# A change to a kernel

A Trainium2 kernel in Tile for eight cores. Each change is traced through the code before it is run; then its result is given, and at the end why.

## The inputs

From the reference program:

~~~python
kernel_name = 'mk_prb_d1_jaxref_r8_4e994b'
_drawn_inputs = setup_float32
def setup_float32(seed: int=0):
    np.random.seed(seed)
    _w = jnp.asarray
    def _L0_attn_setup():
        import jax, jax.numpy as jnp
        import numpy as np
        DIM = 128
        HEADS = 16
        HEAD_DIM = DIM // HEADS
        def get_rope_matrix(seq_len: int, dim: int) -> jnp.ndarray:
            half = dim // 2
            inv_freq = 1.0 / 10000.0 ** (jnp.arange(half, dtype=jnp.float32) / half)
            sinusoid = jnp.arange(seq_len, dtype=jnp.float32)[:, None] * inv_freq[None, :]
            return jnp.concatenate([jnp.cos(sinusoid), jnp.sin(sinusoid)], axis=-1)
        key = jax.random.key(0)
        ks = jax.random.split(key, 6)
        B, T, D = (2, 256, DIM)
        scale = 1.0 / np.sqrt(D)
        return {'x': jax.random.normal(ks[0], (B, T, D), dtype=jnp.float32), 'Wq': jax.random.normal(ks[1], (D, D), dtype=jnp.float32) * scale, 'Wk': jax.random.normal(ks[2], (D, D), dtype=jnp.float32) * scale, 'Wv': jax.random.normal(ks[3], (D, D), dtype=jnp.float32) * scale, 'Wo': jax.random.normal(ks[4], (D, D), dtype=jnp.float32) * scale, 'bo': jax.random.normal(ks[5], (D,), dtype=jnp.float32) * 0.01}
    _L0_attn_in = _L0_attn_setup()
    def _L0_ffn_setup():
        import jax, jax.numpy as jnp
        import numpy as np
        NUM_GEMMS = 8
        HIDDEN = 128
        INTER = 512
        key = jax.random.key(0)
        k_x, k_w1, k_b1, k_w2, k_b2 = jax.random.split(key, 5)
        x = jax.random.normal(k_x, (8, 256, HIDDEN), dtype=jnp.float32)
        s1 = 1.0 / np.sqrt(HIDDEN)
        s2 = 1.0 / np.sqrt(INTER)
        W1 = jax.random.uniform(k_w1, (NUM_GEMMS, INTER, HIDDEN), jnp.float32, -s1, s1)
        b1 = jax.random.uniform(k_b1, (NUM_GEMMS, INTER), jnp.float32, -s1, s1)
        W2 = jax.random.uniform(k_w2, (NUM_GEMMS, HIDDEN, INTER), jnp.float32, -s2, s2)
        b2 = jax.random.uniform(k_b2, (NUM_GEMMS, HIDDEN), jnp.float32, -s2, s2)
        return {'x': x, 'W1': W1, 'b1': b1, 'W2': W2, 'b2': b2}
    _L0_ffn_in = _L0_ffn_setup()
    _d = {'L0_attn_x': _L0_attn_in['x'], 'L0_attn_Wq': _L0_attn_in['Wq'], 'L0_attn_Wk': _L0_attn_in['Wk'], 'L0_attn_Wv': _L0_attn_in['Wv'], 'L0_attn_Wo': _L0_attn_in['Wo'], 'L0_attn_bo': _L0_attn_in['bo'], 'L0_ffn_W1': _L0_ffn_in['W1'], 'L0_ffn_b1': _L0_ffn_in['b1'], 'L0_ffn_W2': _L0_ffn_in['W2'], 'L0_ffn_b2': _L0_ffn_in['b2']}
    _x0 = _d['L0_attn_x']
    _d['L0_attn_x'] = jax.random.normal(jax.random.fold_in(jax.random.key(0), 1), (8, 512, 128), dtype=_x0.dtype)
    del _x0
    return _d
def setup_float32(seed=0):
    import zlib
    import numpy as np
    out = dict(_drawn_inputs(seed))
    spreads = {}
    factors = {'L0_attn_bo': 64.0,
     'L0_ffn_W1': 5.414,
     'L0_ffn_b1': 8.0,
     'L0_ffn_W2': 5.129,
     'L0_ffn_b2': 64.0}
    for name, (base, spread) in spreads.items():
        noise = np.random.default_rng([zlib.crc32(name.encode()), seed]).standard_normal(out[name].shape)
        drawn = base * np.exp(spread * noise) if base else spread * noise
        out[name] = jnp.asarray(drawn.astype(out[name].dtype))
    for name, factor in factors.items():
        out[name] = (out[name] * factor).astype(out[name].dtype)
    return out
def setup_inputs():
    return {k: jnp.asarray(v).astype(jnp.bfloat16) for k, v in setup_float32(0).items()}
~~~

## The kernel

This version passes the check below.

~~~python
import numpy as np
import concourse.bass as bass
import concourse.tile as tile
from concourse import mybir
from concourse.libnrt import ArmIdentity
from concourse.kernels.custom_comms.operand import get_peer_info
ALL = ("core_a", "core_b", "hbm")
T, D, H, HD, C = 512, 128, 16, 8, 4
EPS = 1e-5
BLOCKS = ((0, 256), (256, 128), (384, 128))
GROUP = list(range(8))
def input_shard_spec():
    return {
        "L0_attn_x": (ALL, None, None),
        "L0_ffn_W1": (ALL, None, None),
        "L0_ffn_b1": (ALL, None),
        "L0_ffn_W2": (ALL, None, None),
        "L0_ffn_b2": (ALL, None),
    }
def _rope_gram():
    import ml_dtypes
    half = HD // 2
    inv = (1.0 / 10000.0 ** (np.arange(half, dtype=np.float32) / half)).astype(np.float32)
    ang = np.arange(T, dtype=np.float32)[:, None] * inv[None, :]
    r = np.concatenate([np.cos(ang), np.sin(ang)], axis=-1).astype(np.float64)
    g = np.kron(np.eye(H), r.T @ r)
    hi = g.astype(ml_dtypes.bfloat16)
    lo = (g - hi.astype(np.float64)).astype(ml_dtypes.bfloat16)
    return np.concatenate([hi, lo], axis=1)
def _ident():
    import ml_dtypes
    return np.eye(128).astype(ml_dtypes.bfloat16)
def _send_to_rank0(tc, cc, sem, every, y):
    pa_of = {ArmIdentity(k, n=128).logical: ArmIdentity(k, n=128).pa for k in range(128)}
    for arm in tc.SwitchCoreId([mybir.EngineType.Pool], n=128):
        rank = arm.logical % 8
        root = arm.logical - rank
        if rank:
            to = get_peer_info(arm.pa, pa_of[root])
            cc.remote_dma(
                every[:, rank - 1], y, remote_sem=sem, pid=to.peer_pid, routing_id=to.peer_routing_id,
                dma_engine_mask=to.peer_dma_mask,
            )
        else:
            cc.wait_entry_barrier(synchronizes=[every[:]])
            inc = sum(bin(get_peer_info(pa_of[root + r], arm.pa).peer_dma_mask).count("1") for r in range(1, 8))
            cc.wait_inc(sem, inc, acquire=[every[:]])
def kernel(tc, ins, outs):
    nc = tc.nc
    bf, f32 = mybir.dt.bfloat16, mybir.dt.float32
    ACT = mybir.ActivationFunctionType
    ALU = mybir.AluOpType
    ET = mybir.EngineType
    x = ins["L0_attn_x"][0, :, :].rearrange("(p c) d -> p c d", c=C)
    out = outs[0]
    gram = nc.inline_tensor(_rope_gram(), name="rope_gram")
    eye = nc.inline_tensor(_ident(), name="eye")
    scale = 1.0 / float(np.sqrt(np.float32(HD)))
    with tc.sbuf_pool(name="sb", bufs=1) as sb, tc.psum_pool(name="ps", bufs=3) as ps, tc.psum_pool(
        name="b0", bufs=1
    ) as pb0, tc.psum_pool(name="b1", bufs=1) as pb1:
        every = [sb.tile([128, 7, n // 128 * D], bf, name=f"every{i}") for i, (_, n) in enumerate(BLOCKS)]
        for e in every:
            nc.gpsimd.memset(e[:], 0.0)
        x_sb = sb.tile([128, C, D], bf, name="x_sb")
        ident = sb.tile([128, 128], bf, name="ident")
        wqkv = sb.tile([128, 3, D], bf, name="wqkv")
        gr = sb.tile([128, 2, D], bf, name="gr")
        wo = sb.tile([128, D], bf, name="wo")
        w1 = sb.tile([128, 4, D], bf, name="w1")
        w2 = sb.tile([128, 512], bf, name="w2")
        b1 = sb.tile([128, 4], bf, name="b1")
        brow = sb.tile([1, 2, D], bf, name="brow")
        nc.sync.dma_start(out=x_sb[:, 0:2], in_=x[:, 0:2])
        nc.scalar.dma_start(out=ident[:], in_=eye[:, :])
        nc.sync.dma_start(out=x_sb[:, 2:4], in_=x[:, 2:4])
        nc.scalar.dma_start(out=wqkv[:, 0, :], in_=ins["L0_attn_Wk"][:, :])
        nc.sync.dma_start(out=wqkv[:, 1, :], in_=ins["L0_attn_Wq"][:, :])
        nc.scalar.preload_act_table_set("natural_log_exp_and_others")
        nc.sync.dma_start(out=wqkv[:, 2, :], in_=ins["L0_attn_Wv"][:, :])
        nc.sync.dma_start(out=w2[:], in_=ins["L0_ffn_W2"][0, :, :])
        nc.sync.dma_start(out=w1[:], in_=ins["L0_ffn_W1"][0, :, :].rearrange("(c p) h -> p c h", p=128))
        nc.sync.dma_start(out=gr[:], in_=gram[:, :].rearrange("p (t d) -> p t d", t=2))
        nc.sync.dma_start(out=wo[:], in_=ins["L0_attn_Wo"][:, :])
        with nc.allow_non_contiguous_dma(reason="512 bias values, once"):
            nc.gpsimd.dma_start(out=b1[:], in_=ins["L0_ffn_b1"][0, :].rearrange("(c p) -> p c", p=128))
        nc.gpsimd.dma_start(out=brow[:, 0, :], in_=ins["L0_ffn_b2"][:, :])
        nc.gpsimd.dma_start(out=brow[:, 1, :], in_=ins["L0_attn_bo"][:].rearrange("(o d) -> o d", o=1))
        vpad = sb.tile([128, C, 4, 4, 4, HD], bf, name="vpad")
        onesp = sb.tile([128, 4, 4, HD], bf, name="onesp")
        onesrow = sb.tile([1, 128], bf, name="onesrow")
        epst = sb.tile([128, 1], f32, name="epst")
        mask = sb.tile([128, 4], f32, name="mask")
        xn = sb.tile([128, C, D], bf, name="xn")
        st = sb.tile([128, C, 6], f32, name="st")
        mv = sb.tile([128, C, 2], f32, name="mv")
        lnv = sb.tile([128, C], f32, name="lnv")
        rstd = sb.tile([128, C], f32, name="rstd")
        xnT = sb.tile([128, T], bf, name="xnT")
        kT = sb.tile([128, T], bf, name="kT")
        qm = sb.tile([128, 4, T], bf, name="qm")
        wo2 = sb.tile([128, D], bf, name="wo2")
        wf = sb.tile([128, D], bf, name="wf")
        bias = sb.tile([1, D], bf, name="bias")
        w2T = sb.tile([128, 4, D], bf, name="w2T")
        base = sb.tile([128, C, D], f32, name="base")
        with tc.collective(
            replica_groups=[GROUP], shared_outs=[e[:] for e in every], sems=len(BLOCKS)
        ) as cc, tc.manual_schedule(engines={ET.PE, ET.Activation, ET.DVE}):
            nc.vector.memset(epst[:], EPS)
            nc.vector.memset(onesrow[:], 1.0)
            nc.vector.memset(onesp[:], 0.0)
            for s in range(4):
                nc.vector.memset(onesp[:, s, s, :], 1.0)
            nc.vector.memset(vpad[:], 0.0)
            def stats(hf):
                for c in (2 * hf, 2 * hf + 1):
                    nc.vector.bn_stats(out=st[:, c, :], in_=x_sb[:, c, :])
                for c in (2 * hf, 2 * hf + 1):
                    nc.vector.bn_aggr(out=mv[:, c, :], in_=st[:, c, :])
                cs = slice(2 * hf, 2 * hf + 2)
                nc.scalar.activation(lnv[:, cs], mv[:, cs, 1], ACT.Ln, bias=epst[:])
                nc.scalar.activation(rstd[:, cs], lnv[:, cs], ACT.Exp, scale=-0.5)
            def norm(hf):
                for c in (2 * hf, 2 * hf + 1):
                    nc.vector.tensor_scalar(
                        out=xn[:, c, :], in0=x_sb[:, c, :], scalar1=mv[:, c, 0:1], scalar2=rstd[:, c : c + 1],
                        op0=ALU.subtract, op1=ALU.mult,
                    )
            def transp(hf):
                xnT_ps = pb1.tile([128, 256], bf, tag="b1", name="xnT_ps")
                for i in range(2):
                    nc.tensor.transpose(xnT_ps[:, i * 128 : (i + 1) * 128], xn[:, 2 * hf + i, :], ident[:])
                return xnT_ps
            def hs(hf):
                return slice(hf * 256, hf * 256 + 256)
            def projqk(pool, tag, hf):
                qk = pool.tile([128, 2, 256], f32, tag=tag, name="qk_ps")
                for i in range(2):
                    nc.tensor.matmul(qk[:, i, :], wqkv[:, i, :], xnT[:, hs(hf)], start=True, stop=True)
                return qk
            def mask_q(qk, hf, s):
                nc.vector.tensor_scalar(
                    out=qm[:, s, hs(hf)], in0=qk[:, 1, :], scalar1=mask[:, s : s + 1], scalar2=None, op0=ALU.mult
                )
            def projv(hf):
                v_ps = pb1.tile([128, 2, 4, 4, HD], f32, tag="b1", name="v_ps")
                for i in range(2):
                    c = 2 * hf + i
                    nc.tensor.matmul(
                        v_ps[:, i].rearrange("p j s d -> p (j s d)"), xnT[:, c * 128 : (c + 1) * 128],
                        wqkv[:, 2, :], start=True, stop=True,
                    )
                return v_ps
            def put_v(v_ps, hf):
                for s in range(4):
                    nc.vector.tensor_copy(vpad[:, 2 * hf : 2 * hf + 2, :, s, s, :], v_ps[:, :, :, s, :])
            stats(0)
            nc.vector.tensor_reduce(
                out=mask[:], in_=ident[:].rearrange("p (j s d) -> p s j d", j=4, s=4),
                axis=mybir.AxisListType.XY, op=ALU.add,
            )
            norm(0)
            xa = transp(0)
            nc.scalar.copy(xnT[:, 0:256], xa[:])
            qk0 = projqk(pb0, "b0", 0)
            nc.scalar.copy(kT[:, 0:256], qk0[:, 0, :])
            mask_q(qk0, 0, 0)
            v0 = projv(0)
            def step_masks0():
                for s in range(1, 4):
                    mask_q(qk0, 0, s)
                put_v(v0, 0)
            def step_stats1():
                stats(1)
                norm(1)
            def step_x1():
                xb = transp(1)
                nc.vector.tensor_copy(xnT[:, 256:512], xb[:])
            def step_qk1():
                qk1 = projqk(pb1, "b1", 1)
                nc.vector.tensor_copy(kT[:, 256:512], qk1[:, 0, :])
                for s in range(4):
                    mask_q(qk1, 1, s)
            def step_v1():
                put_v(projv(1), 1)
            def step_w2():
                w2T_ps = pb1.tile([128, 4, D], bf, tag="b1", name="w2T_ps")
                for c in range(4):
                    nc.tensor.transpose(w2T_ps[:, c, :], w2[:, c * 128 : (c + 1) * 128], ident[:])
                nc.vector.tensor_copy(w2T[:], w2T_ps[:])
            def step_fold():
                fold = pb1.tile([128, 3, D], f32, tag="b1", name="fold")
                nc.tensor.matmul(fold[:, 0, :], gr[:, 0, :], wo[:], start=True, stop=False)
                nc.tensor.matmul(fold[:, 0, :], gr[:, 1, :], wo[:], start=False, stop=True)
                for c in range(4):
                    nc.tensor.matmul(fold[:, 1, :], w1[:, c, :], w2T[:, c, :], start=(c == 0), stop=(c == 3))
                for c in range(4):
                    nc.tensor.matmul(fold[0:1, 2, :], b1[:, c : c + 1], w2T[:, c, :], start=(c == 0), stop=False)
                for i in range(2):
                    nc.tensor.matmul(fold[0:1, 2, :], onesrow[:, 0:1], brow[:, i, :], start=False, stop=(i == 1))
                nc.vector.tensor_copy(wo2[:], fold[:, 0, :])
                nc.vector.tensor_copy(wf[:], fold[:, 1, :])
                nc.vector.tensor_copy(bias[:], fold[0:1, 2, :])
            def step_ffn():
                f_ps = pb1.tile([128, C, D], f32, tag="b1", name="f_ps")
                for c in range(C):
                    nc.tensor.matmul(f_ps[:, c, :], xnT[:, c * 128 : (c + 1) * 128], wf[:], start=True, stop=False)
                    nc.tensor.matmul(f_ps[:, c, :], onesrow[:], bias[:], start=False, stop=True)
                nc.vector.tensor_tensor(out=base[:], in0=f_ps[:], in1=x_sb[:], op=ALU.add)
            groups = []
            for b, (n0, n) in enumerate(BLOCKS):
                cw = 2 * 256 // n // 1
                for c0 in range(0, C, cw):
                    for s in range(4):
                        groups.append((b, s, list(range(c0, c0 + cw)), c0 == 0 and s == 0, c0 + cw == C and s == 3))
            accs = {}
            def scores(g):
                b, s, cs, _, _ = g
                n0, n = BLOCKS[b]
                tiles = []
                for jp in range(2):
                    tiles.append(ps.tile([128, 2, len(cs), n], f32, tag="s", name="sps"))
                for jp in range(2):
                    for i, c in enumerate(cs):
                        for jj in range(2):
                            j = 2 * jp + jj
                            nc.tensor.matmul(
                                tiles[jp][:, jj, i, :],
                                kT[32 * j : 32 * j + 32, c * 128 : (c + 1) * 128],
                                qm[32 * j : 32 * j + 32, s, n0 : n0 + n],
                                start=True, stop=True, tile_position=(32 * j, 0),
                            )
                pts = []
                for jp in range(2):
                    pt = sb.tile([128, 2, len(cs), n], bf, tag="pt", bufs=6, name="pt")
                    nc.scalar.activation(pt[:], tiles[jp][:], ACT.Exp, scale=scale)
                    pts.append(pt)
                return pts
            def pv(g, pts):
                b, s, cs, first, last = g
                n = BLOCKS[b][1]
                if b not in accs:
                    pool, tag = (pb0, "b0") if b % 2 == 0 else (pb1, "b1")
                    accs[b] = pool.tile([128, 2, n], f32, tag=tag, name="acc")
                acc = accs[b]
                for i, c in enumerate(cs):
                    for kind in range(2):
                        for j in range(4):
                            lhsT = vpad[:, c, j, s] if kind == 0 else onesp[:, s]
                            nc.tensor.matmul(
                                acc[32 * j : 32 * j + 32, kind, :],
                                lhsT.rearrange("p q d -> p (q d)"),
                                pts[j // 2][:, j % 2, i, :],
                                start=first and i == 0 and kind == 0,
                                stop=last and i == len(cs) - 1,
                                skip_group_check=True,
                                tile_position=(0, 32 * j),
                            )
            def epilogue(b):
                n0, n = BLOCKS[b]
                k = n // 128
                acc = accs[b]
                rt = sb.tile([128, n], f32, tag=f"rt{b}", name="rt")
                onT = sb.tile([128, n], bf, tag=f"onT{b}", name="onT")
                if b == len(BLOCKS) - 1:
                    lt = sb.tile([128, n], f32, tag="lt", name="lt")
                    nc.scalar.activation(lt[:], acc[:, 1, :], ACT.Ln)
                    nc.scalar.activation(rt[:], lt[:], ACT.Exp, scale=-1.0)
                else:
                    nc.vector.reciprocal(rt[:], acc[:, 1, :])
                nc.vector.tensor_tensor(out=onT[:], in0=acc[:, 0, :], in1=rt[:], op=ALU.mult)
                yp = acc[:, 1, :].rearrange("p (c d) -> p c d", c=k)
                y = sb.tile([128, k, D], bf, tag=f"y{b}", name="y")
                def rest():
                    for c in range(k):
                        nc.tensor.matmul(
                            yp[:, c, :], onT[:, c * 128 : (c + 1) * 128], wo2[:], start=True, stop=True,
                            skip_group_check=True,
                        )
                    c0 = n0 // 128
                    nc.vector.tensor_tensor(out=y[:], in0=yp, in1=base[:, c0 : c0 + k, :], op=ALU.add)
                    yf = y[:].rearrange("p c d -> p (c d)")
                    _send_to_rank0(tc, cc, cc.sems[b], every[b], yf)
                    dst = out[:, :, :].rearrange("r (p c) d -> p r (c d)", c=C)[:, :, n0 // 128 * D : (n0 // 128 + k) * D]
                    nc.scalar.dma_start(out=dst[:, 0, :], in_=yf)
                    nc.sync.dma_start(out=dst[:, 1:8, :], in_=every[b][:])
                return rest
            steps = {
                0: [step_masks0],
                1: [step_stats1, step_x1],
                2: [step_qk1],
                3: [step_v1],
                4: [step_w2],
                5: [step_fold],
                6: [step_ffn],
            }
            prev = None
            later = {}
            for gi, g in enumerate(groups):
                pts = scores(g)
                for f in later.pop(gi, []):
                    f()
                for f in steps.get(gi, []):
                    f()
                if prev is not None:
                    pv(*prev)
                    if prev[0][4]:
                        rest = epilogue(prev[0][0])
                        later.setdefault(gi + 2, []).append(rest)
                prev = (g, pts)
            pv(*prev)
            epilogue(prev[0][0])()
~~~

## The check

Each version is built for the chip and then run in the instruction-level simulator with its race detector on. The run must end, and the outputs must be finite and agree with the reference within bounds. A version can fail by a data race, a semaphore race, a deadlock, NaN or inf, wrong values, a read of memory that it has not written, or a refusal by the build. The simulator fills memory that was never written with NaN and refuses most reads of bytes that still belong to an earlier tile. Tile gives a tile its slot at its first write; tiles of one tag take their slots in the order in which the code first writes them, while other ready work may be reordered; a deadlock over slots is found when the kernel is built.

## Change 1, to the kernel above

~~~diff
--- before.py
+++ after.py
@@ -7,8 +7,9 @@
 ALL = ("core_a", "core_b", "hbm")
 T, D, H, HD, C = 512, 128, 16, 8, 4
 EPS = 1e-5
-BLOCKS = ((0, 256), (256, 128), (384, 128))
+BLOCKS = ((0, 0, 128), (2, 0, 64), (2, 64, 128))
 GROUP = list(range(8))
+SAFE = 35.0
 def input_shard_spec():
     return {
         "L0_attn_x": (ALL, None, None),
@@ -27,9 +28,6 @@
     hi = g.astype(ml_dtypes.bfloat16)
     lo = (g - hi.astype(np.float64)).astype(ml_dtypes.bfloat16)
     return np.concatenate([hi, lo], axis=1)
-def _ident():
-    import ml_dtypes
-    return np.eye(128).astype(ml_dtypes.bfloat16)
 def _send_to_rank0(tc, cc, sem, every, y):
     pa_of = {ArmIdentity(k, n=128).logical: ArmIdentity(k, n=128).pa for k in range(128)}
     for arm in tc.SwitchCoreId([mybir.EngineType.Pool], n=128):
@@ -42,153 +40,204 @@
                 dma_engine_mask=to.peer_dma_mask,
             )
         else:
-            cc.wait_entry_barrier(synchronizes=[every[:]])
+            cc.wait_entry_barrier(synchronizes=[every])
             inc = sum(bin(get_peer_info(pa_of[root + r], arm.pa).peer_dma_mask).count("1") for r in range(1, 8))
-            cc.wait_inc(sem, inc, acquire=[every[:]])
+            cc.wait_inc(sem, inc, acquire=[every])
 def kernel(tc, ins, outs):
     nc = tc.nc
     bf, f32 = mybir.dt.bfloat16, mybir.dt.float32
     ACT = mybir.ActivationFunctionType
     ALU = mybir.AluOpType
     ET = mybir.EngineType
+    AX = mybir.AxisListType
+    V = nc.vector
     x = ins["L0_attn_x"][0, :, :].rearrange("(p c) d -> p c d", c=C)
     out = outs[0]
     gram = nc.inline_tensor(_rope_gram(), name="rope_gram")
-    eye = nc.inline_tensor(_ident(), name="eye")
     scale = 1.0 / float(np.sqrt(np.float32(HD)))
     with tc.sbuf_pool(name="sb", bufs=1) as sb, tc.psum_pool(name="ps", bufs=3) as ps, tc.psum_pool(
         name="b0", bufs=1
     ) as pb0, tc.psum_pool(name="b1", bufs=1) as pb1:
-        every = [sb.tile([128, 7, n // 128 * D], bf, name=f"every{i}") for i, (_, n) in enumerate(BLOCKS)]
-        for e in every:
-            nc.gpsimd.memset(e[:], 0.0)
-        x_sb = sb.tile([128, C, D], bf, name="x_sb")
-        ident = sb.tile([128, 128], bf, name="ident")
-        wqkv = sb.tile([128, 3, D], bf, name="wqkv")
-        gr = sb.tile([128, 2, D], bf, name="gr")
-        wo = sb.tile([128, D], bf, name="wo")
-        w1 = sb.tile([128, 4, D], bf, name="w1")
-        w2 = sb.tile([128, 512], bf, name="w2")
-        b1 = sb.tile([128, 4], bf, name="b1")
-        brow = sb.tile([1, 2, D], bf, name="brow")
+        def keep(shape, name, dt=bf):
+            return sb.tile(shape, dt, name=name)
+        x_sb = keep([128, C, D], "x_sb")
+        ident = keep([128, 128], "ident")
+        cen = keep([128, 128], "cen")
+        zero = keep([128, 128], "zero")
+        wqkv = keep([128, 3, D], "wqkv")
+        wc = keep([128, 2, D], "wc")
+        gr = keep([128, 2, D], "gr")
+        wo = keep([128, D], "wo")
+        w1 = keep([128, 4, D], "w1")
+        w2 = keep([128, 512], "w2")
+        b1 = keep([128, 4], "b1")
+        brow = keep([1, 2, D], "brow")
+        every = [keep([128, 7, 2 * D], f"every{i}") for i in range(2)]
+        vpad = keep([128, C, 4, 4, 4, HD], "vpad")
+        onesp = keep([128, 4, 4, HD], "onesp")
+        ones = keep([128, 128], "ones")
+        mask = keep([128, 4], "mask", f32)
+        heads = keep([128, 32], "heads")
+        xT = keep([128, 256], "xT")
+        varb = keep([128, 2], "varb")
+        half = keep([128, 2], "half", f32)
+        epst = keep([128, 1], "epst", f32)
+        lnb = keep([128, 256], "lnb", f32)
+        rbs = keep([128, 256], "rbs", f32)
+        xn = keep([128, C, D], "xn")
+        st = keep([128, C, 6], "st", f32)
+        mv = keep([128, C, 2], "mv", f32)
+        rstd = keep([128, C], "rstd", f32)
+        xnT = keep([128, T], "xnT")
+        kT = keep([128, T], "kT")
+        qT = keep([128, T], "qT")
+        qm = keep([128, 4, T], "qm")
+        wo2 = keep([128, D], "wo2")
+        wf = keep([128, D], "wf")
+        bias = keep([1, D], "bias")
+        w2T = keep([128, 4, D], "w2T")
+        base = keep([128, C, D], "base", f32)
+        sq = keep([128, 2, T], "sq")
+        top = keep([64, 1], "top")
+        row = keep([1, 64], "row", f32)
+        worst = keep([1, 1], "worst", f32)
+        flag = keep([1, 1], "flag", mybir.dt.int32)
         nc.sync.dma_start(out=x_sb[:, 0:2], in_=x[:, 0:2])
-        nc.scalar.dma_start(out=ident[:], in_=eye[:, :])
+        nc.gpsimd.memset(ident[:], 0.0)
+        nc.gpsimd.affine_select(
+            out=ident[:], in_=ident[:], compare_op=ALU.not_equal, fill=1.0, base=0, pattern=[[-1, 128]],
+            channel_multiplier=1,
+        )
+        nc.sync.dma_start(out=wqkv[:, 0, :], in_=ins["L0_attn_Wk"][:, :])
+        nc.gpsimd.dma_start(out=wqkv[:, 1, :], in_=ins["L0_attn_Wq"][:, :])
+        nc.scalar.preload_act_table_set("natural_log_exp_and_others")
         nc.sync.dma_start(out=x_sb[:, 2:4], in_=x[:, 2:4])
-        nc.scalar.dma_start(out=wqkv[:, 0, :], in_=ins["L0_attn_Wk"][:, :])
-        nc.sync.dma_start(out=wqkv[:, 1, :], in_=ins["L0_attn_Wq"][:, :])
-        nc.scalar.preload_act_table_set("natural_log_exp_and_others")
         nc.sync.dma_start(out=wqkv[:, 2, :], in_=ins["L0_attn_Wv"][:, :])
         nc.sync.dma_start(out=w2[:], in_=ins["L0_ffn_W2"][0, :, :])
         nc.sync.dma_start(out=w1[:], in_=ins["L0_ffn_W1"][0, :, :].rearrange("(c p) h -> p c h", p=128))
         nc.sync.dma_start(out=gr[:], in_=gram[:, :].rearrange("p (t d) -> p t d", t=2))
         nc.sync.dma_start(out=wo[:], in_=ins["L0_attn_Wo"][:, :])
+        nc.gpsimd.memset(every[1][:], 0.0)
         with nc.allow_non_contiguous_dma(reason="512 bias values, once"):
             nc.gpsimd.dma_start(out=b1[:], in_=ins["L0_ffn_b1"][0, :].rearrange("(c p) -> p c", p=128))
         nc.gpsimd.dma_start(out=brow[:, 0, :], in_=ins["L0_ffn_b2"][:, :])
         nc.gpsimd.dma_start(out=brow[:, 1, :], in_=ins["L0_attn_bo"][:].rearrange("(o d) -> o d", o=1))
-        vpad = sb.tile([128, C, 4, 4, 4, HD], bf, name="vpad")
-        onesp = sb.tile([128, 4, 4, HD], bf, name="onesp")
-        onesrow = sb.tile([1, 128], bf, name="onesrow")
-        epst = sb.tile([128, 1], f32, name="epst")
-        mask = sb.tile([128, 4], f32, name="mask")
-        xn = sb.tile([128, C, D], bf, name="xn")
-        st = sb.tile([128, C, 6], f32, name="st")
-        mv = sb.tile([128, C, 2], f32, name="mv")
-        lnv = sb.tile([128, C], f32, name="lnv")
-        rstd = sb.tile([128, C], f32, name="rstd")
-        xnT = sb.tile([128, T], bf, name="xnT")
-        kT = sb.tile([128, T], bf, name="kT")
-        qm = sb.tile([128, 4, T], bf, name="qm")
-        wo2 = sb.tile([128, D], bf, name="wo2")
-        wf = sb.tile([128, D], bf, name="wf")
-        bias = sb.tile([1, D], bf, name="bias")
-        w2T = sb.tile([128, 4, D], bf, name="w2T")
-        base = sb.tile([128, C, D], f32, name="base")
         with tc.collective(
             replica_groups=[GROUP], shared_outs=[e[:] for e in every], sems=len(BLOCKS)
         ) as cc, tc.manual_schedule(engines={ET.PE, ET.Activation, ET.DVE}):
-            nc.vector.memset(epst[:], EPS)
-            nc.vector.memset(onesrow[:], 1.0)
-            nc.vector.memset(onesp[:], 0.0)
+            V.memset(zero[:], 0.0)
+            V.memset(half[:], -0.5)
+            V.memset(epst[:], EPS)
+            V.memset(ones[:], 1.0)
+            V.memset(onesp[:], 0.0)
             for s in range(4):
-                nc.vector.memset(onesp[:, s, s, :], 1.0)
-            nc.vector.memset(vpad[:], 0.0)
+                V.memset(onesp[:, s, s, :], 1.0)
+            V.memset(heads[:], 0.0)
+            V.memset(every[0][:], 0.0)
+            V.tensor_reduce(
+                out=mask[:], in_=ident[:].rearrange("p (j s d) -> p s j d", j=4, s=4), axis=AX.XY, op=ALU.add
+            )
+            with nc.allow_low_precision("0 and 1"):
+                V.tensor_reduce(out=heads[:, 0:H], in_=ident[:].rearrange("p (h d) -> p h d", h=H), axis=AX.X, op=ALU.add)
+            V.tensor_scalar(out=cen[:], in0=ident[:], scalar1=-1.0 / D, scalar2=None, op0=ALU.add)
+            warm = ps.tile([128, 2, 512], f32, tag="s", name="warm")
+            def spin(k, n=128):
+                for _ in range(k):
+                    nc.tensor.matmul(warm[:, 0, 0:n], zero[:], zero[:, 0:n], start=True, stop=True)
+            def hs(hf):
+                return slice(hf * 256, hf * 256 + 256)
+            def cs2(hf):
+                return (2 * hf, 2 * hf + 1)
             def stats(hf):
-                for c in (2 * hf, 2 * hf + 1):
-                    nc.vector.bn_stats(out=st[:, c, :], in_=x_sb[:, c, :])
-                for c in (2 * hf, 2 * hf + 1):
-                    nc.vector.bn_aggr(out=mv[:, c, :], in_=st[:, c, :])
-                cs = slice(2 * hf, 2 * hf + 2)
-                nc.scalar.activation(lnv[:, cs], mv[:, cs, 1], ACT.Ln, bias=epst[:])
-                nc.scalar.activation(rstd[:, cs], lnv[:, cs], ACT.Exp, scale=-0.5)
+                for c in cs2(hf):
+                    V.bn_stats(out=st[:, c, :], in_=x_sb[:, c, :])
+                for c in cs2(hf):
+                    V.bn_aggr(out=mv[:, c, :], in_=st[:, c, :])
             def norm(hf):
-                for c in (2 * hf, 2 * hf + 1):
-                    nc.vector.tensor_scalar(
+                c = slice(2 * hf, 2 * hf + 2)
+                nc.gpsimd.tensor_scalar(out=rstd[:, c], in0=mv[:, c, 1], scalar1=EPS, scalar2=None, op0=ALU.add)
+                nc.gpsimd.tensor_tensor(out=rstd[:, c], in0=rstd[:, c], in1=half[:], op=ALU.pow)
+                for c in cs2(hf):
+                    nc.gpsimd.tensor_scalar(
                         out=xn[:, c, :], in0=x_sb[:, c, :], scalar1=mv[:, c, 0:1], scalar2=rstd[:, c : c + 1],
                         op0=ALU.subtract, op1=ALU.mult,
                     )
+            def put_mask(hf, s):
+                V.tensor_scalar(
+                    out=qm[:, s, hs(hf)], in0=qT[:, hs(hf)], scalar1=mask[:, s : s + 1], scalar2=None, op0=ALU.mult
+                )
+            spin(16)
+            stats(0)
+            V.tensor_copy(varb[:], mv[:, 0:2, 1])
+            norm(0)
+            xT_ps = ps.tile([128, 256], bf, tag="s", name="xT_ps")
+            for c in range(2):
+                nc.tensor.transpose(xT_ps[:, c * 128 : (c + 1) * 128], x_sb[:, c, :], ident[:])
+            nc.scalar.copy(xT[:], xT_ps[:])
+            wc_ps = ps.tile([128, 2, D], f32, tag="s", name="wc_ps")
+            spin(2)
+            nc.tensor.matmul(wc_ps[:, 0, :], cen[:], wqkv[:, 0, :], start=True, stop=True)
+            nc.scalar.copy(wc[:, 0, :], wc_ps[:, 0, :])
+            nc.tensor.matmul(wc_ps[:, 1, :], cen[:], wqkv[:, 1, :], start=True, stop=True)
+            nc.scalar.copy(wc[:, 1, :], wc_ps[:, 1, :])
+            spin(3)
+            qk0 = pb0.tile([128, 2, 256], f32, tag="b0", name="qk0")
+            rb = pb1.tile([128, 256], f32, tag="b1", name="rb")
+            nc.tensor.matmul(qk0[:, 0, :], wc[:, 0, :], xT[:], start=True, stop=True)
+            for c in range(2):
+                nc.tensor.matmul(
+                    rb[:, c * 128 : (c + 1) * 128], varb[:, c : c + 1].broadcast_to([128, 128]), ident[:],
+                    start=True, stop=True,
+                )
+            nc.tensor.matmul(qk0[:, 1, :], wc[:, 1, :], xT[:], start=True, stop=True)
+            nc.scalar.activation(lnb[:], rb[:], ACT.Ln, bias=epst[:])
+            nc.scalar.activation(rbs[:], lnb[:], ACT.Exp, scale=-0.5)
+            V.tensor_tensor(out=kT[:, 0:256], in0=qk0[:, 0, :], in1=rbs[:], op=ALU.mult)
+            V.scalar_tensor_tensor(
+                out=qm[:, 0, 0:256], in0=qk0[:, 1, :], scalar=mask[:, 0:1], in1=rbs[:], op0=ALU.mult, op1=ALU.mult
+            )
+            V.tensor_tensor(out=qT[:, 0:256], in0=qk0[:, 1, :], in1=rbs[:], op=ALU.mult)
+            spin(4)
             def transp(hf):
                 xnT_ps = pb1.tile([128, 256], bf, tag="b1", name="xnT_ps")
-                for i in range(2):
-                    nc.tensor.transpose(xnT_ps[:, i * 128 : (i + 1) * 128], xn[:, 2 * hf + i, :], ident[:])
-                return xnT_ps
-            def hs(hf):
-                return slice(hf * 256, hf * 256 + 256)
-            def projqk(pool, tag, hf):
-                qk = pool.tile([128, 2, 256], f32, tag=tag, name="qk_ps")
-                for i in range(2):
-                    nc.tensor.matmul(qk[:, i, :], wqkv[:, i, :], xnT[:, hs(hf)], start=True, stop=True)
-                return qk
-            def mask_q(qk, hf, s):
-                nc.vector.tensor_scalar(
-                    out=qm[:, s, hs(hf)], in0=qk[:, 1, :], scalar1=mask[:, s : s + 1], scalar2=None, op0=ALU.mult
-                )
+                for i, c in enumerate(cs2(hf)):
+                    nc.tensor.transpose(xnT_ps[:, i * 128 : (i + 1) * 128], xn[:, c, :], ident[:])
+                V.tensor_copy(xnT[:, hs(hf)], xnT_ps[:])
             def projv(hf):
                 v_ps = pb1.tile([128, 2, 4, 4, HD], f32, tag="b1", name="v_ps")
-                for i in range(2):
-                    c = 2 * hf + i
+                for i, c in enumerate(cs2(hf)):
                     nc.tensor.matmul(
                         v_ps[:, i].rearrange("p j s d -> p (j s d)"), xnT[:, c * 128 : (c + 1) * 128],
                         wqkv[:, 2, :], start=True, stop=True,
                     )
-                return v_ps
-            def put_v(v_ps, hf):
                 for s in range(4):
-                    nc.vector.tensor_copy(vpad[:, 2 * hf : 2 * hf + 2, :, s, s, :], v_ps[:, :, :, s, :])
-            stats(0)
-            nc.vector.tensor_reduce(
-                out=mask[:], in_=ident[:].rearrange("p (j s d) -> p s j d", j=4, s=4),
-                axis=mybir.AxisListType.XY, op=ALU.add,
-            )
-            norm(0)
-            xa = transp(0)
-            nc.scalar.copy(xnT[:, 0:256], xa[:])
-            qk0 = projqk(pb0, "b0", 0)
-            nc.scalar.copy(kT[:, 0:256], qk0[:, 0, :])
-            mask_q(qk0, 0, 0)
-            v0 = projv(0)
-            def step_masks0():
-                for s in range(1, 4):
-                    mask_q(qk0, 0, s)
-                put_v(v0, 0)
-            def step_stats1():
+                    V.tensor_copy(vpad[:, 2 * hf : 2 * hf + 2, :, s, s, :], v_ps[:, :, :, s, :])
+            def step_first():
+                put_mask(0, 1)
+                transp(0)
+                put_mask(0, 2)
+                put_mask(0, 3)
+            def step_v0():
+                projv(0)
                 stats(1)
                 norm(1)
-            def step_x1():
-                xb = transp(1)
-                nc.vector.tensor_copy(xnT[:, 256:512], xb[:])
             def step_qk1():
-                qk1 = projqk(pb1, "b1", 1)
-                nc.vector.tensor_copy(kT[:, 256:512], qk1[:, 0, :])
+                qk1 = pb1.tile([128, 2, 256], f32, tag="b1", name="qk1")
+                for i in range(2):
+                    nc.tensor.matmul(qk1[:, i, :], wqkv[:, i, :], xnT[:, 256:512], start=True, stop=True)
+                V.tensor_copy(kT[:, 256:512], qk1[:, 0, :])
+                V.tensor_copy(qT[:, 256:512], qk1[:, 1, :])
+            def step_v1():
+                projv(1)
                 for s in range(4):
-                    mask_q(qk1, 1, s)
-            def step_v1():
-                put_v(projv(1), 1)
+                    put_mask(1, s)
             def step_w2():
                 w2T_ps = pb1.tile([128, 4, D], bf, tag="b1", name="w2T_ps")
                 for c in range(4):
                     nc.tensor.transpose(w2T_ps[:, c, :], w2[:, c * 128 : (c + 1) * 128], ident[:])
-                nc.vector.tensor_copy(w2T[:], w2T_ps[:])
+                V.tensor_copy(w2T[:], w2T_ps[:])
+                V.tensor_tensor(out=sq[:, 0, :], in0=kT[:], in1=kT[:], op=ALU.mult)
+                V.tensor_tensor(out=sq[:, 1, :], in0=qT[:], in1=qT[:], op=ALU.mult)
             def step_fold():
                 fold = pb1.tile([128, 3, D], f32, tag="b1", name="fold")
                 nc.tensor.matmul(fold[:, 0, :], gr[:, 0, :], wo[:], start=True, stop=False)
@@ -198,48 +247,119 @@
                 for c in range(4):
                     nc.tensor.matmul(fold[0:1, 2, :], b1[:, c : c + 1], w2T[:, c, :], start=(c == 0), stop=False)
                 for i in range(2):
-                    nc.tensor.matmul(fold[0:1, 2, :], onesrow[:, 0:1], brow[:, i, :], start=False, stop=(i == 1))
-                nc.vector.tensor_copy(wo2[:], fold[:, 0, :])
-                nc.vector.tensor_copy(wf[:], fold[:, 1, :])
-                nc.vector.tensor_copy(bias[:], fold[0:1, 2, :])
+                    nc.tensor.matmul(fold[0:1, 2, :], ones[0:1, 0:1], brow[:, i, :], start=False, stop=(i == 1))
+                V.tensor_copy(wo2[:], fold[:, 0, :])
+                V.tensor_copy(wf[:], fold[:, 1, :])
+                V.tensor_copy(bias[:], fold[0:1, 2, :])
             def step_ffn():
                 f_ps = pb1.tile([128, C, D], f32, tag="b1", name="f_ps")
                 for c in range(C):
                     nc.tensor.matmul(f_ps[:, c, :], xnT[:, c * 128 : (c + 1) * 128], wf[:], start=True, stop=False)
-                    nc.tensor.matmul(f_ps[:, c, :], onesrow[:], bias[:], start=False, stop=True)
-                nc.vector.tensor_tensor(out=base[:], in0=f_ps[:], in1=x_sb[:], op=ALU.add)
+                    nc.tensor.matmul(f_ps[:, c, :], ones[0:1, :], bias[:], start=False, stop=True)
+                V.tensor_tensor(out=base[:], in0=f_ps[:], in1=x_sb[:], op=ALU.add)
+            def step_norms():
+                n2 = pb1.tile([64, T], f32, tag="b1", name="n2")
+                for i in range(2):
+                    nc.tensor.matmul(
+                        n2[32 * i : 32 * i + 32, :], heads[:], sq[:, i, :], start=True, stop=True,
+                        tile_position=(0, 32 * i), skip_group_check=True,
+                    )
+                with nc.allow_low_precision("a bound"):
+                    V.tensor_reduce(out=top[:], in_=n2[:], axis=AX.X, op=ALU.max)
+            def step_flag():
+                bT = pb1.tile([1, 64], bf, tag="b1", name="bT")
+                nc.tensor.transpose(bT[:], top[:], ident[0:64, 0:64])
+                V.tensor_copy(row[:], bT[:])
+                V.tensor_tensor(out=row[:, 0:32], in0=row[:, 0:32], in1=row[:, 32:64], op=ALU.mult)
+                V.tensor_reduce(out=worst[:], in_=row[:, 0:32], axis=AX.X, op=ALU.max)
+                V.tensor_scalar(
+                    out=flag[:], in0=worst[:], scalar1=(SAFE / scale) ** 2, scalar2=None, op0=ALU.is_le
+                )
+            def safe_attention(tiles, pts):
+                vn = keep([128, C, 128], "vn")
+                hm = keep([128, H], "hm", f32)
+                av = keep([128, T], "av", f32)
+                avb = keep([128, T], "avb")
+                V.tensor_copy(hm[:], heads[:, 0:H])
+                for c in range(C):
+                    for s in range(4):
+                        V.tensor_copy(
+                            vn[:, c].rearrange("p (j s d) -> p j s d", j=4, s=4)[:, :, s, :], vpad[:, c, :, s, s, :]
+                        )
+                V.memset(av[:], 0.0)
+                with tc.For_i(0, H, 1) as h:
+                    qh = keep([128, T], "qh")
+                    V.tensor_scalar(out=qh[:], in0=qT[:], scalar1=hm[:, bass.ds(h, 1)], scalar2=None, op0=ALU.mult)
+                    o = ps.tile([128, T], f32, tag="s", name="o_ps")
+                    for c in range(C):
+                        cols = slice(c * 128, (c + 1) * 128)
+                        sp = pb1.tile([128, T], f32, tag="b1", name="row_ps")
+                        nc.tensor.matmul(sp[:], qh[:, cols], kT[:], start=True, stop=True)
+                        nmx = sb.tile([128, 1], f32, tag="nmx", bufs=2, name="nmx")
+                        rs = sb.tile([128, 1], f32, tag="rs", bufs=2, name="rs")
+                        pr = sb.tile([128, T], bf, tag="pr", bufs=2, name="pr")
+                        V.tensor_reduce(out=nmx[:], in_=sp[:], axis=AX.X, op=ALU.max)
+                        V.tensor_scalar(out=nmx[:], in0=nmx[:], scalar1=-scale, scalar2=None, op0=ALU.mult)
+                        nc.scalar.activation(pr[:], sp[:], ACT.Exp, bias=nmx[:], scale=scale, accum_out=rs[:])
+                        V.reciprocal(rs[:], rs[:])
+                        V.tensor_scalar(out=pr[:], in0=pr[:], scalar1=rs[:], scalar2=None, op0=ALU.mult)
+                        tp = pb1.tile([128, C, 128], bf, tag="b1", name="tp_ps")
+                        prT = sb.tile([128, C, 128], bf, tag="prT", bufs=2, name="prT")
+                        for m in range(C):
+                            nc.tensor.transpose(tp[:, m, :], pr[:, m * 128 : (m + 1) * 128], ident[:])
+                        V.tensor_copy(prT[:], tp[:])
+                        for m in range(C):
+                            nc.tensor.matmul(o[:, cols], vn[:, m, :], prT[:, m, :], start=(m == 0), stop=(m == C - 1))
+                    V.scalar_tensor_tensor(
+                        out=av[:], in0=o[:], scalar=hm[:, bass.ds(h, 1)], in1=av[:], op0=ALU.mult, op1=ALU.add
+                    )
+                V.tensor_copy(avb[:], av[:])
+                yp = pb1.tile([128, C, D], f32, tag="b1", name="ysafe_ps")
+                for c in range(C):
+                    nc.tensor.matmul(yp[:, c, :], avb[:, c * 128 : (c + 1) * 128], wo2[:], start=True, stop=True)
+                V.tensor_tensor(out=base[:], in0=yp[:], in1=base[:], op=ALU.add)
+                V.memset(wo2[:], 0.0)
+                V.memset(qm[:], 0.0)
+                V.memset(accs[0][:, 0, :], 0.0)
+                V.memset(accs[0][:, 1, :], 1.0)
+                for t in tiles:
+                    V.memset(t[:], 0.0)
+                for pt in pts:
+                    V.memset(pt[:], 1.0)
             groups = []
-            for b, (n0, n) in enumerate(BLOCKS):
-                cw = 2 * 256 // n // 1
+            for b, (bc, p0, p1) in enumerate(BLOCKS):
+                cw = 512 // (2 * (p1 - p0))
                 for c0 in range(0, C, cw):
                     for s in range(4):
                         groups.append((b, s, list(range(c0, c0 + cw)), c0 == 0 and s == 0, c0 + cw == C and s == 3))
             accs = {}
             def scores(g):
                 b, s, cs, _, _ = g
-                n0, n = BLOCKS[b]
-                tiles = []
-                for jp in range(2):
-                    tiles.append(ps.tile([128, 2, len(cs), n], f32, tag="s", name="sps"))
+                bc, p0, p1 = BLOCKS[b]
+                n = 2 * (p1 - p0)
+                tiles = [ps.tile([128, 2, len(cs), n], f32, tag="s", name="sps") for _ in range(2)]
                 for jp in range(2):
                     for i, c in enumerate(cs):
                         for jj in range(2):
                             j = 2 * jp + jj
+                            q = qm[32 * j : 32 * j + 32, s, bc * 128 : bc * 128 + 256]
                             nc.tensor.matmul(
-                                tiles[jp][:, jj, i, :],
+                                tiles[jp][:, jj, i, :].rearrange("p (c q) -> p c q", c=2),
                                 kT[32 * j : 32 * j + 32, c * 128 : (c + 1) * 128],
-                                qm[32 * j : 32 * j + 32, s, n0 : n0 + n],
+                                q.rearrange("p (c q) -> p c q", c=2)[:, :, p0:p1],
                                 start=True, stop=True, tile_position=(32 * j, 0),
                             )
+                return tiles
+            def exps(g, tiles):
                 pts = []
-                for jp in range(2):
-                    pt = sb.tile([128, 2, len(cs), n], bf, tag="pt", bufs=6, name="pt")
-                    nc.scalar.activation(pt[:], tiles[jp][:], ACT.Exp, scale=scale)
+                for t in tiles:
+                    pt = sb.tile(list(t.shape), bf, tag="pt", bufs=6, name="pt")
+                    nc.scalar.activation(pt[:], t[:], ACT.Exp, scale=scale)
                     pts.append(pt)
                 return pts
             def pv(g, pts):
                 b, s, cs, first, last = g
-                n = BLOCKS[b][1]
+                n = 2 * (BLOCKS[b][2] - BLOCKS[b][1])
                 if b not in accs:
                     pool, tag = (pb0, "b0") if b % 2 == 0 else (pb1, "b1")
                     accs[b] = pool.tile([128, 2, n], f32, tag=tag, name="acc")
@@ -258,56 +378,62 @@
                                 tile_position=(0, 32 * j),
                             )
             def epilogue(b):
-                n0, n = BLOCKS[b]
-                k = n // 128
+                bc, p0, p1 = BLOCKS[b]
+                w = p1 - p0
+                n = 2 * w
                 acc = accs[b]
-                rt = sb.tile([128, n], f32, tag=f"rt{b}", name="rt")
-                onT = sb.tile([128, n], bf, tag=f"onT{b}", name="onT")
+                rt = keep([128, n], f"rt{b}", f32)
+                onT = keep([128, n], f"onT{b}")
                 if b == len(BLOCKS) - 1:
-                    lt = sb.tile([128, n], f32, tag="lt", name="lt")
+                    lt = keep([128, n], "lt", f32)
                     nc.scalar.activation(lt[:], acc[:, 1, :], ACT.Ln)
                     nc.scalar.activation(rt[:], lt[:], ACT.Exp, scale=-1.0)
                 else:
-                    nc.vector.reciprocal(rt[:], acc[:, 1, :])
-                nc.vector.tensor_tensor(out=onT[:], in0=acc[:, 0, :], in1=rt[:], op=ALU.mult)
-                yp = acc[:, 1, :].rearrange("p (c d) -> p c d", c=k)
-                y = sb.tile([128, k, D], bf, tag=f"y{b}", name="y")
+                    V.reciprocal(rt[:], acc[:, 1, :])
+                V.tensor_tensor(out=onT[:], in0=acc[:, 0, :], in1=rt[:], op=ALU.mult)
                 def rest():
-                    for c in range(k):
+                    yp = (pb0 if b % 2 == 0 else pb1).tile([128, 2, D], f32, tag=f"b{b % 2}", name="y_ps")
+                    y = keep([128, 2, D], f"y{b}")
+                    for c in range(2):
                         nc.tensor.matmul(
-                            yp[:, c, :], onT[:, c * 128 : (c + 1) * 128], wo2[:], start=True, stop=True,
-                            skip_group_check=True,
+                            yp[p0:p1, c, :], onT[:, c * w : (c + 1) * w], wo2[:], start=True, stop=True,
+                            skip_group_check=True, tile_position=(0, p0),
                         )
-                    c0 = n0 // 128
-                    nc.vector.tensor_tensor(out=y[:], in0=yp, in1=base[:, c0 : c0 + k, :], op=ALU.add)
-                    yf = y[:].rearrange("p c d -> p (c d)")
-                    _send_to_rank0(tc, cc, cc.sems[b], every[b], yf)
-                    dst = out[:, :, :].rearrange("r (p c) d -> p r (c d)", c=C)[:, :, n0 // 128 * D : (n0 // 128 + k) * D]
+                    V.tensor_tensor(out=y[p0:p1], in0=yp[p0:p1], in1=base[p0:p1, bc : bc + 2, :], op=ALU.add)
+                    yf = y[p0:p1].rearrange("p c d -> p (c d)")
+                    box = every[min(b, 1)]
+                    _send_to_rank0(tc, cc, cc.sems[b], box[p0:p1], yf)
+                    dst = out[:, :, :].rearrange("r (p c) d -> p r (c d)", c=C)[p0:p1, :, bc * D : (bc + 2) * D]
                     nc.scalar.dma_start(out=dst[:, 0, :], in_=yf)
-                    nc.sync.dma_start(out=dst[:, 1:8, :], in_=every[b][:])
+                    nc.sync.dma_start(out=dst[:, 1:8, :], in_=box[p0:p1])
                 return rest
             steps = {
-                0: [step_masks0],
-                1: [step_stats1, step_x1],
-                2: [step_qk1],
-                3: [step_v1],
-                4: [step_w2],
-                5: [step_fold],
-                6: [step_ffn],
+                0: ([step_first], []),
+                1: ([step_v0], [lambda: transp(1)]),
+                2: ([step_qk1], [step_v1]),
+                3: ([step_w2], [step_fold]),
+                4: ([step_ffn], [step_norms]),
+                5: ([step_flag], []),
             }
             prev = None
             later = {}
+            safe = None
             for gi, g in enumerate(groups):
-                pts = scores(g)
-                for f in later.pop(gi, []):
-                    f()
-                for f in steps.get(gi, []):
+                tiles = scores(g)
+                if gi == 8:
+                    with tc.If(safe == 0):
+                        safe_attention(tiles, prev[1])
+                pts = exps(g, tiles)
+                if gi == 6:
+                    safe = nc.values_load(flag[0:1, 0:1], min_val=0, max_val=1)
+                for f in later.pop(gi, []) + steps.get(gi, ([], []))[0]:
                     f()
                 if prev is not None:
                     pv(*prev)
                     if prev[0][4]:
-                        rest = epilogue(prev[0][0])
-                        later.setdefault(gi + 2, []).append(rest)
+                        later.setdefault(gi + 2, []).append(epilogue(prev[0][0]))
+                for f in steps.get(gi, ([], []))[1]:
+                    f()
                 prev = (g, pts)
             pv(*prev)
             epilogue(prev[0][0])()
~~~

### Trace

1. The diff, in order.
- `BLOCKS` becomes `(chunk, p0, p1)` triples; `SAFE` is added; `_ident` goes.
- `_send_to_rank0` takes a slice instead of a tile.
- All SBUF tiles are made through `keep`; `every` shrinks to two boxes, with three semaphores.
- `ident` is built on GpSimd; the DMA loads are reordered.
- The memset block changes: `zero`, `half`, `epst`, `ones`, `onesp`, `heads` and `every[0]` are set on DVE, `every[1]` on GpSimd.
- `spin` writes a `warm` PSUM tile of tag "s"; `norm` moves to GpSimd; the first Q/K half comes from centred weights and a broadcast variance (`rb`, tag "b1").
- `put_v` is merged into `projv`; masks read `qT`.
- `step_norms`, `step_flag`, `safe_attention` and a `tc.If` at `gi == 8` are added.
- Scores split from exps; the epilogue gets its own `y_ps` tile and partition slices.

2. PSUM space. Tag "s" is sized by its largest tile: `warm` is 2·512·4 = 4096 bytes, two banks. Scores are [2,2,256] fp32 for block 0 and [2,4,128] for the others, also 4096. Three slots make six banks. "b0" holds `qk0` and `acc`, 2·256·4 = 2048, one bank. "b1" holds at most 2048 (`f_ps`, `n2`, `qk1`; `fold` is 1536). The total is eight banks, which fits.

3. Group counts. Block 0: n = 256, cw = 512//256 = 2, giving 2·4 = 8 groups, gi 0 to 7. Blocks 1 and 2: n = 128, cw = 4, four groups each, gi 8 to 11 and 12 to 15. A score output per `(jj, i)` is 256 or 128 columns; jj = 1 starts 2048 bytes in, so no matmul crosses a bank.

4. Do tag-"s" slots cycle? First writes run `warm`, `xT_ps`, `wc_ps`, then the first two score tiles. `warm`'s last writer is `spin(4)`, issued before the scores on PE. `xT_ps` is read by `nc.scalar.copy(xT[:], xT_ps[:])` earlier. Nothing waits on later work.

5. Do tags "b0" and "b1" cycle? "b0": `qk0`, last read by the `qT` multiply; `acc` of block 0 first written at gi = 1; `y_ps` at gi = 10, after `epilogue(0)` at gi = 8 has read `acc`; `acc` of block 2 at gi = 13, after block 0's `y` add. "b1": the step tiles end with `bT` at gi = 5, `acc` of block 1 begins at gi = 9, and its `y_ps` at gi = 14. Each predecessor's readers are issued earlier in the code, so these waits end.

6. Are step products ready in time? `kT[:, 256:512]` is written at gi = 2; chunks 2 and 3 are first scored at gi = 4. `qm` half 1 is written at gi = 2 and first read at gi = 8. `wo2` comes at gi = 3, `base` at gi = 4, both first used at gi = 10. `qm[:, 1..3]` for half 0 are written by `step_first` at gi = 0, before `scores` of gi = 1. This order holds.

7. The flag path. `top` is [64,1], written whole from `n2`'s two 32-row matmuls; `heads` columns 16 to 31 are zeroed by `V.memset(heads[:], 0.0)`, so `n2` rows are all written. `bT` is [1,64], `row` is filled by the copy, `flag` is written at gi = 5 and loaded at gi = 6. The threshold is (35·√8)², about 9800; normalised inputs with unit-scale weights give head norms squared of tens, so the product of two stays well below and the `If` is not expected to be taken.

8. New operands. `scalar_tensor_tensor` takes one tensor from PSUM (`qk0`) and one from SBUF (`rbs`), within the limit of one PSUM tensor input that the Trainium skill's PSUM page states. GpSimd's `norm` reads only `mv`, `x_sb`, `half`, `rstd`, all SBUF. Whether GpSimd takes `pow` the Trainium skill does not say; the printed lines show no refusal.

9. Epilogue slices. Block 2 writes `yp[64:128]` with M = 64 and `tile_position=(0, 64)`, which matches the output's start partition. `y`, `base` and the box all use `p0:p1`. `every[1]` is shared by blocks 1 and 2 on disjoint partitions 0–63 and 64–127, with separate semaphores `cc.sems[1]` and `cc.sems[2]`.

10. First writers of each tile read whole. `xT`, `wc`, `w2T`, `sq` are filled completely before use, `xn` half by half. `onesp` has its zero memset and then the diagonal ones. `zero` is memset. What remains is `vpad`.

11. Who writes `vpad`, shaped [128, C, 4, 4, 4, HD]? The old code had `nc.vector.memset(vpad[:], 0.0)` after the `onesp` loop. The diff removes that line. In its place stand `V.memset(heads[:], 0.0)` and `V.memset(every[0][:], 0.0)`; neither GpSimd memset names it (`ident`, `every[1]`). Its only writer now is `V.tensor_copy(vpad[:, 2 * hf : 2 * hf + 2, :, s, s, :], v_ps[:, :, :, s, :])`, the diagonal s = q. Per `(c, j)`, 4·8 of 128 elements are written; three quarters are not.

12. Who reads the rest? In `pv`, kind 0 takes `lhsT = vpad[:, c, j, s]`, [128, 4, 8], flattened to 32 columns. First trip, gi = 1: b = 0, s = 0, c = 0, j = 0 reads `vpad[:, 0, 0, 0, 0:4, :]`; only q = 0, columns 0–7, is written by `projv(0)`. Columns 8–31 were never written. A middle trip, s = 2, has only columns 16–23 written, and the last, s = 3, only 24–31.

13. Could another line cover those bytes? The tile is allocated once, so no earlier tile's zeros are inherited by any printed rule. `safe_attention` only reads `vpad`, again on the diagonal. The matmul on PE therefore takes unwritten SBUF as its stationary operand on every schedule. Were the read let through, the NaN fill would spread: acc rows 8–31 of each quadrant become NaN at s = 0, the other s values add NaN to rows 0–7, and `onT` and every output row follow.

14. Weighing. Steps 2 to 9 show no certain earlier fault. The unwritten `vpad` read in the first `pv` at gi = 1 is certain and comes before any output. The root event is a read of never-written memory; NaN in the accumulator would be its consequence if the read were let through, so naming it as NaN is the nearest alternative. The forecast is failure by an unwritten read.

Verdict before the run: it reads memory that it has not written, or goes out of bounds (chance of passing: 3 in 100).

### Result

The version read memory that it had not written, or went out of bounds.

~~~text
concourse.bass_interp.WorkerFailure: Worker process crashed during simulation: 1 (exit code 1), 2 (exit code 1), 3 (exit code 1), 4 (exit code 1), 5 (exit code 1), 6 (exit code 1), 7 (exit code 1), 8 (exit code 1)
Worker 1 raised RuntimeError: Attempt to read data for sbuf tensor vpad_120 (id: 20) accessed memory that's partially uninitialized
(The other workers' errors are in this exception's `raised`, and on stderr.)
~~~

## Trying a fix

Steps 11 and 12 found this fault: the message's sbuf tensor vpad_120, partially uninitialized, is the `vpad` whose `nc.vector.memset(vpad[:], 0.0)` the change dropped, so `projv` fills only the diagonal. A repair must zero the whole tile before the first `projv`; the DVE memset block, where the line stood, does so.

~~~diff
--- before.py
+++ after.py
@@ -135,4 +135,5 @@
             V.memset(heads[:], 0.0)
             V.memset(every[0][:], 0.0)
+            V.memset(vpad[:], 0.0)
             V.tensor_reduce(
                 out=mask[:], in_=ident[:].rearrange("p (j s d) -> p s j d", j=4, s=4), axis=AX.XY, op=ALU.add
~~~

The memset stands before every `projv` copy on the same engine, so all 128 columns per `(c, j)` are written before `pv` reads them, with zeros off the diagonal. It adds no tile, so the space totals stay. The risk is a second fault behind the first: the new `tc.If` with its loop, rows outside a block's partitions, or the shared `every[1]` with two semaphores. None shows as certain in the code, so a pass is likelier than not. Chance of passing: 77 in 100.

The patched version failed with a data race.

~~~text
concourse.bass_interp.WorkerRaceCondition: Worker process crashed during simulation: 1 (exit code 1)
Worker 1 raised bass_rust.RaceCondition: Multi-core race on every0_118: prior op issued by core 0, current op issued by core 7 (detected on core 0)
WRITE(every0_118) without proper synchronization with prior op WRITE(every0_118) which is core 0 DVE instruction #11, but this WRITE is only synchronized with core 0 DVE instructions through #0.
Prior Instruction I-182 : DVE Memset wait:S[DMAHOSTGEN0_88]>=16 out=[dt.uint32@every0_118_set:[[896, 128], [1, 896]]] mode=Const constant=0  update:S[DVE_88]++1 layer=timed_kernel
[cut]
~~~

### A second try, on top of the first

The first fault is gone; another one that it hid now shows. On core 0 a write issued by core 7 into `every0_118` is not ordered after core 0's DVE instruction #11, a Memset of 128 rows by 896 uint32 words, which is [128, 7, 256] bf16. The change set `V.memset(every[0][:], 0.0)` inside `tc.collective`, eleventh after `zero`, `half`, `epst`, `ones`, five for `onesp`, and `heads`. The sender knows core 0's DVE only through #0. Both boxes were cleared before the collective in the passing kernel, and `every[1]` still is. Likely the entry signal covers only the work traced before the collective. The message is cut before the current instruction. A repair can clear the box before that entry; moving the line beside `every[1]`'s keeps it on DVE.

~~~diff
--- before.py
+++ after.py
@@ -118,4 +118,5 @@
         nc.sync.dma_start(out=gr[:], in_=gram[:, :].rearrange("p (t d) -> p t d", t=2))
         nc.sync.dma_start(out=wo[:], in_=ins["L0_attn_Wo"][:, :])
+        V.memset(every[0][:], 0.0)
         nc.gpsimd.memset(every[1][:], 0.0)
         with nc.allow_non_contiguous_dma(reason="512 bias values, once"):
@@ -134,5 +135,4 @@
                 V.memset(onesp[:, s, s, :], 1.0)
             V.memset(heads[:], 0.0)
-            V.memset(every[0][:], 0.0)
             V.memset(vpad[:], 0.0)
             V.tensor_reduce(
~~~

With both clears ahead of `tc.collective`, a peer that has passed the entry barrier should be ordered after them, as in the passing kernel. The box stays written on the seven ranks that only copy it out. No tile or slot is added. The risk is that the entry does not cover DVE work as it covers GpSimd work, or that the `tc.If` or the halves of `every[1]` hide a third fault. A pass is likelier than not. Chance of passing: 80 in 100.

The patched version passed the check.

The pass shows that the two hunks together are enough; the patched version was not run on a chip. The patch cures both faults. It gives up only clearing `every[0]` in the opening block of the manual schedule; GpSimd, beside `every[1]`, would be another place for that memset. In the second try, "Both boxes were cleared before the collective in the passing kernel" is false: that kernel had three boxes. In the first try, "A repair must zero the whole tile" is too strict: zeros off the diagonal would be enough, since `projv` writes the rest. No run shows the `tc.If` branch taken.

## Why change 1 failed

The statement of the check gives the first rule: a read of memory that the version has not written can fail it. Before change 1, `nc.vector.memset(vpad[:], 0.0)` supplied the zeros off the diagonal.

The second rule is that a core's own writes to a buffer in `shared_outs` must be ordered against its peers' writes to the same bytes, here before them. The race message and the pass after the move bear it out. The loop `for e in every:` with its GpSimd memset stood ahead of `tc.collective` and protected the boxes.

A chip could be harmed by the missing `vpad` zeros (not run). A matmul computes `lhsT.T @ rhs`, as the Trainium skill's TensorE page states, so any nonzero bytes left off the diagonal would add into other heads' rows of `acc`.

The trace in hindsight. The forecast was right for the first fault. Step 11 decided it, by looking for a second writer of `vpad` and finding only the diagonal copy; steps 12 and 13 carry it to the read.

The trace missed the race that this fault hid. Step 1 notes that `every[0]` is set on DVE, and step 11 quotes its memset, but no step asks whether it stands before or inside `tc.collective`. Step 9 looks at the partitions and semaphores of `every[1]` and not at the order of the clears against the peers' writes.

False details:
- Step 1, "All SBUF tiles are made through `keep`": `pt`, `nmx`, `rs`, `pr` and `prT` use `sb.tile`.
- Step 1, "masks read `qT`": the first, `qm[:, 0, 0:256]`, reads `qk0[:, 1, :]`.
- Step 6, "both first used at gi = 10": `safe_attention` reads `wo2` and `base` inside the `If` at gi = 8.

Step 7 estimates that the branch is not taken; no printed line shows that. Step 8's doubt about `pow` is settled for the check: change 1 has it on GpSimd, and the patched version, which keeps it there, passed.

To carry over. When a change rewrites an initialisation block, list each removed memset and, for tiles later filled only in part, such as a block diagonal, count the elements that the remaining writers cover against those that a matmul reads. List each moved memset too: the clear of a buffer that peers write must be ordered before their writes, which a place ahead of `tc.collective` gives here.
